# A change to a kernel

A Trainium2 kernel in raw Bass for eight cores. Each change is traced through the code before it is run; then its result is given, and at the end why.

## The inputs

From the reference program:

~~~python
kernel_name = 'mk_seq_preln_d1_jaxref_1024_644334'
def setup_inputs(seed: int = 0):
    np.random.seed(seed)
    _w = jnp.asarray
    def _L0_attn_setup():
        import jax, jax.numpy as jnp
        import numpy as np
        B, S, D = (4, 4096, 1024)
        key = jax.random.key(seed)
        ks = jax.random.split(key, 7)
        scale = 1.0 / np.sqrt(D)
        return {'x': jax.random.normal(ks[0], (B, S, D), dtype=jnp.float32), 'Wk': jax.random.normal(ks[1], (D, D), dtype=jnp.float32) * scale, 'bk': jax.random.normal(ks[2], (D,), dtype=jnp.float32) * scale, 'Wv': jax.random.normal(ks[3], (D, D), dtype=jnp.float32) * scale, 'bv': jax.random.normal(ks[4], (D,), dtype=jnp.float32) * scale, 'Wq': jax.random.normal(ks[5], (D, D), dtype=jnp.float32) * scale, 'bq': jax.random.normal(ks[6], (D,), dtype=jnp.float32) * scale}
    _L0_attn_in = _L0_attn_setup()
    def _L0_ffn_setup():
        import jax, jax.numpy as jnp
        import numpy as np
        MODEL_DIM = 1024
        HIDDEN = 2048
        NUM_GROUPS = 2
        EXPERTS_PER_GP = 4
        NUM_EXPERTS = NUM_GROUPS * EXPERTS_PER_GP
        TOP_K = 2
        B, T = (2, 2048)
        def _swiglu(x):
            a, b = jnp.split(x, 2, axis=-1)
            return jax.nn.silu(a) * b
        key = jax.random.key(seed)
        ks = jax.random.split(key, 7)
        s = 0.02
        return {'x': jax.random.normal(ks[0], (B, T, MODEL_DIM), jnp.float32), 'w_in': jax.random.normal(ks[1], (HIDDEN * 2, MODEL_DIM), jnp.float32) * s, 'w_out': jax.random.normal(ks[2], (MODEL_DIM, HIDDEN), jnp.float32) * s, 'w1': jax.random.normal(ks[3], (HIDDEN * 2, MODEL_DIM), jnp.float32) * s, 'w2': jax.random.normal(ks[4], (NUM_EXPERTS, MODEL_DIM, HIDDEN), jnp.float32) * s, 'wg': jax.random.normal(ks[5], (NUM_GROUPS, MODEL_DIM), jnp.float32) * s, 'we': jax.random.normal(ks[6], (NUM_EXPERTS, MODEL_DIM), jnp.float32) * s, 'gb': jnp.zeros((NUM_GROUPS,), jnp.float32), 'eb': jnp.zeros((NUM_EXPERTS,), jnp.float32)}
    _L0_ffn_in = _L0_ffn_setup()
    _d = {
        "L0_attn_x": _L0_attn_in["x"],
        "L0_attn_Wk": _L0_attn_in["Wk"],
        "L0_attn_bk": _L0_attn_in["bk"],
        "L0_attn_Wv": _L0_attn_in["Wv"],
        "L0_attn_bv": _L0_attn_in["bv"],
        "L0_attn_Wq": _L0_attn_in["Wq"],
        "L0_attn_bq": _L0_attn_in["bq"],
        "L0_ffn_w_in": _L0_ffn_in["w_in"],
        "L0_ffn_w_out": _L0_ffn_in["w_out"],
        "L0_ffn_w1": _L0_ffn_in["w1"],
        "L0_ffn_w2": _L0_ffn_in["w2"],
        "L0_ffn_wg": _L0_ffn_in["wg"],
        "L0_ffn_we": _L0_ffn_in["we"],
        "L0_ffn_gb": _L0_ffn_in["gb"],
        "L0_ffn_eb": _L0_ffn_in["eb"],
    }
    _x0 = _d["L0_attn_x"]
    _d["L0_attn_x"] = jax.random.normal(jax.random.fold_in(jax.random.key(seed), 1), (4, 8192, 1024), dtype=_x0.dtype)
    del _x0
    return _d
~~~

## The kernel

This version passes the check below. Parts that the changes do not touch are left out, as marked.

~~~python
import math
from collections import deque
from contextlib import ExitStack
import numpy as np
import ml_dtypes
import concourse.bass as bass
import concourse.mybir as mybir
from concourse.bass_utils import run_bass_kernel_spmd
F32 = mybir.dt.float32
BF16 = mybir.dt.bfloat16
I32 = mybir.dt.int32
ALU = mybir.AluOpType
ACTF = mybir.ActivationFunctionType
AX = mybir.AxisListType
BF = ml_dtypes.bfloat16
D = 1024
HID = 2048
NE = 8
NCORES = 8
BIG = 1e30
SB0 = 16640
C0 = 1.0 / 32.0
CLASSES = ((0, 1), (0, 2), (0, 3), (1, 3), (1, 2), (2, 3),
           (4, 5), (4, 6), (4, 7), (5, 7), (5, 6), (6, 7))
def _chunkmaj(a, p=128):
    R, C = a.shape
    return np.ascontiguousarray(
        a.reshape(R // p, p, C).transpose(1, 0, 2).reshape(p, (R // p) * C)
    )
def _make_consts():
    N = D
# ... lines 32 to 57 left out
def _pieces_16(w):
    a = w.reshape(16, 128, 8, 128)
    return np.ascontiguousarray(a.transpose(0, 3, 2, 1).reshape(16, 128, 1024))
def build_nc(T=4096, TP=4096):
    assert T == 4096 and TP == 4096
    NT = T // 128
    NPT = TP // 128
    nc = bass.Bass("TRN2", target_bir_lowering=False)
    x_d = nc.dram_tensor("x", [T, D], F32, kind="ExternalInput")
    xp_d = nc.dram_tensor("xp", [TP, D], F32, kind="ExternalInput")
    mask_d = nc.dram_tensor("mask", [128, 1], F32, kind="ExternalInput")
    wk_d = nc.dram_tensor("Wk", [128, 8 * D], F32, kind="ExternalInput")
    wv_d = nc.dram_tensor("Wv", [128, 8 * D], F32, kind="ExternalInput")
    wq_d = nc.dram_tensor("Wq", [128, 8 * D], F32, kind="ExternalInput")
    bk_d = nc.dram_tensor("bk", [128, 8], F32, kind="ExternalInput")
    bv_d = nc.dram_tensor("bv", [128, 8], F32, kind="ExternalInput")
    bq_d = nc.dram_tensor("bq", [128, 8], F32, kind="ExternalInput")
    ft_d = nc.dram_tensor("ft", [128, 4 * D], BF16, kind="ExternalInput")
    gm_d = nc.dram_tensor("gmat", [128, 8 * 512], BF16, kind="ExternalInput")
    id_d = nc.dram_tensor("ident", [128, 128], F32, kind="ExternalInput")
    lt_d = nc.dram_tensor("ltri", [128, 128], F32, kind="ExternalInput")
    wia_d = nc.dram_tensor("w_inT_a", [16, 128, D], F32, kind="ExternalInput")
    wib_d = nc.dram_tensor("w_inT_b", [16, 128, D], F32, kind="ExternalInput")
    w1a_d = nc.dram_tensor("w1T_a", [16, 128, D], F32, kind="ExternalInput")
    w1b_d = nc.dram_tensor("w1T_b", [16, 128, D], F32, kind="ExternalInput")
    wo_d = nc.dram_tensor("w_outT", [128, 16 * D], F32, kind="ExternalInput")
    w2_d = nc.dram_tensor("w2T", [NE, 128, 16 * D], F32, kind="ExternalInput")
    wg_d = nc.dram_tensor("wgT", [128, 80], F32, kind="ExternalInput")
    gb_d = nc.dram_tensor("gbeb", [128, 10], F32, kind="ExternalInput")
    out_d = nc.dram_tensor("out", [T, D], F32, kind="ExternalOutput")
    x1s_d = nc.dram_tensor("x1s", [T, D], F32)
    hi_d = nc.dram_tensor("hi_s", [T, D], BF16)
    hs_d = nc.dram_tensor("hs_s", [NT, 128, 16, 128], BF16)
    y0_d = nc.dram_tensor("y0_s", [T, D], F32)
    rec_d = nc.dram_tensor("rec_s", [T, 16], F32)
    PE, DVE, ACT, SP, PL = nc.tensor, nc.vector, nc.scalar, nc.sync, nc.gpsimd
    with ExitStack() as glob:
        sem = lambda name: glob.enter_context(nc.semaphore(name))
        def at(name, kb, shape, dt):
            return nc.alloc_sbuf_tensor_at(name, shape, dt, offset=SB0 + int(kb * 1024))
        cofs = [204 * 1024]
        def cst(name, shape, dt):
            n = shape[1] * (2 if dt == BF16 else 4)
            o = cofs[0]
            cofs[0] += (n + 31) // 32 * 32
            assert SB0 + cofs[0] <= 229368
            return nc.alloc_sbuf_tensor_at(name, shape, dt, offset=SB0 + o)
# ... lines 105 to 131 left out
        P = [glob.enter_context(nc.psum_tensor(f"P{i}", [128, D], F32)) for i in range(4)]
        hiT = at("hiT", 0, [128, 8 * T], BF16)
# ... lines 134 to 136 left out
        CST = 128
# ... lines 138 to 158 left out
        ss = [sem(f"ss{i}") for i in range(2)]
# ... lines 160 to 170 left out
        sc_k = sem("sc_k")
        sc_v = sem("sc_v")
        sc_cq = sem("sc_cq")
# ... lines 174 to 186 left out
        sv_x1 = sem("sv_x1")
# ... lines 188 to 191 left out
        sc_hT = sem("sc_hT")
        s_hst = [sem(f"s_hst{i}") for i in range(2)]
        with ExitStack() as stA:
# ... lines 195 to 204 left out
            with ExitStack() as stF:
# ... lines 206 to 218 left out
                def wsrc(p, k):
                    return wch[:, (p % 3 * 2 + k) * D:(p % 3 * 2 + k + 1) * D]
                def w_load(p):
                    if p >= 3:
                        PL.wait_ge(sv_w, p - 2)
                    w, jp = divmod(p, 4)
                    for k in range(2):
                        c = jp + 4 * k
                        PL.dma_start(wsrc(p, k), w_ds[w].ap()[:, c * D:(c + 1) * D]
                                     ).then_inc(s_w[p % 3], 16)
                def w_sum(p):
                    ACT.wait_ge(s_w[p % 3], 32 * (p // 3 + 1))
                    for k in range(2):
                        ai = ACT.activation(junk[:, k * D:(k + 1) * D], wsrc(p, k), ACTF.Identity, scale=-1.0 / D,
                                            accum_out=wsum[:, 2 * p + k:2 * p + k + 1])
                    ACT.drain()
                    ACT.nop().then_inc(sc_w, 1)
# ... lines 236 to 273 left out
                def fold_evac(g, ps):
                    w, dc = divmod(g, 8)
                    ACT.wait_ge(st_f, g + 1)
                    dst = wts[w][:, dc * D:(dc + 1) * D].rearrange("p (r e k) -> p e r k", r=2, e=2)
                    src = ps.ap().rearrange("p (e r k) -> p e r k", r=2, e=2)
                    ACT.activation(dst, src, ACTF.Identity,
                                   scale=math.sqrt(2.0) if w == 0 else 1.0).then_inc(sc_f, 1)
                for p in range(3):
                    w_load(p)
# ... lines 283 to 295 left out
                GTOT = NPT + NT
# ... lines 297 to 300 left out
                def xsrc(g):
                    return xf[:, (g % 4) * D:(g % 4 + 1) * D]
                def sp_load(g):
                    if g >= 4:
                        SP.wait_ge(*(done[g - 4] if g - 4 < NPT else (sv_td, g - 3 - NPT)))
                    ap = xp_t[g] if g < NPT else x_t[g - NPT]
                    s = sx[g % 4]
                    cnt_sp[g % 4] += 16
                    ld_need[g] = (s, cnt_sp[g % 4])
                    SP.dma_start(xsrc(g), ap).then_inc(s, 16)
                def d_stats(g):
                    DVE.wait_ge(*ld_need[g])
                    if g >= 4 and done[g - 4][0] is sc_ap:
                        DVE.wait_ge(*done[g - 4])
                    DVE.bn_stats(stats[:, 0:6], xsrc(g)[:, 0:512])
                    DVE.bn_stats(stats[:, 6:12], xsrc(g)[:, 512:1024])
                    DVE.drain()
                    DVE.bn_aggr(aggr[:, 2 * (g % 4):2 * (g % 4) + 2], stats[:, :])
                    DVE.drain()
                    DVE.engine_nop().then_inc(sv_st, 1)
# ... lines 321 to 353 left out
                def a_lnapply(g):
                    r = g % 4
                    t = g - NPT
                    ACT.wait_ge(sv_st, g + 1)
                    if g >= 4 and done[g - 4][0] is sv_ln:
                        ACT.wait_ge(*done[g - 4])
                    if t >= 2:
                        ACT.wait_ge(st_xT, t - 1)
                    ACT.activation(rcol[:, 2 * r + 1:2 * r + 2], aggr[:, 2 * r + 1:2 * r + 2],
                                   ACTF.Ln, bias=eps_c[:, 0:1])
                    ACT.activation(m2c[:, r:r + 1], aggr[:, 2 * r:2 * r + 1], ACTF.Copy, scale=-1.0)
                    ACT.drain()
                    ACT.activation(rcol[:, 2 * r:2 * r + 1], rcol[:, 2 * r + 1:2 * r + 2],
                                   ACTF.Exp, scale=-0.5)
                    ACT.drain()
                    ACT.activation(m2c[:, r:r + 1], m2c[:, r:r + 1], ACTF.Identity,
                                   scale=rcol[:, 2 * r:2 * r + 1], bias=posc[:, 0:1])
                    ACT.drain()
                    dst = xln_all[:, g * D:(g + 1) * D] if t < 0 else xln_b[:, (g % 2) * D:(g % 2 + 1) * D]
                    ACT.activation(dst, xsrc(g), ACTF.Identity,
                                   scale=rcol[:, 2 * r:2 * r + 1], bias=m2c[:, r:r + 1]
                                   ).then_inc(sc_ap, 1)
                    cnt_ln["act"] += 1
                    done[g] = (sc_ap, cnt_ln["act"])
                BANK = [P[i // 2][:, (i % 2) * 512:(i % 2 + 1) * 512] for i in range(8)]
                STREAM = ((0, 0, 512, 0, 0), (0, 512, 1024, 1, 0), (1, 128, 640, 2, 0),
# ... lines 380 to 382 left out
                REST = ((5, 640, 1024, 7, 0), (7, 896, 1024, 7, 384))
# ... lines 384 to 395 left out
                def gram_evac(eng, part):
                    r, a, b, k, o = part
                    f = ACT.copy if eng is ACT else DVE.tensor_copy
                    return f(m_sb[:, r * D + a:r * D + b], BANK[k][:, o:o + b - a])
                def gram_tr(r, k):
# ... lines 401 to 406 left out
                    DVE.tensor_copy(
                        m_sb.ap().rearrange("p (q n) -> p q n", q=8)[:, r + 1:8, r * 128:(r + 1) * 128],
                        b[:, 0:(7 - r) * 128].rearrange("p (q n) -> p q n", n=128)).then_inc(sv_mt, 1)
                def p_trX(t):
                    PE.wait_ge(*done[NPT + t])
                    if t == 0:
                        PE.wait_ge(sv_m, 8)
                    else:
                        PE.wait_ge(sc_k, t)
                    xl = xln_b[:, (t % 2) * D:(t % 2 + 1) * D]
                    for cc in range(8):
                        mi = PE.matmul(ps_kv[:, cc * 128:(cc + 1) * 128],
                                       xl[:, cc * 128:(cc + 1) * 128], id_b[:, :],
                                       start=True, stop=True)
                    mi.then_inc(st_xT, 1)
                def a_evacX(t):
                    ACT.wait_ge(st_xT, t + 1)
                    if t >= 2:
                        ACT.wait_ge(st_v, 2 * (t - 1))
                    ACT.copy(xT_b[:, (t % 2) * D:(t % 2 + 1) * D], ps_kv[:, :]).then_inc(sc_xT, 1)
                def _pj(ps, xt, wt, dc, h):
                    return PE.matmul(ps[:, 512 * h:512 * (h + 1)],
                                     xt[:, dc * 128:(dc + 1) * 128],
                                     wt[:, dc * D + 512 * h: dc * D + 512 * (h + 1)],
                                     start=(dc == 0), stop=(dc == 7))
                def p_projK(t):
                    PE.wait_ge(sc_xT, t + 1)
                    xt = xT_b[:, (t % 2) * D:(t % 2 + 1) * D]
                    for dc in range(8):
                        for h in range(2):
                            mi = _pj(ps_kv, xt, wtk_b, dc, h)
                    mi.then_inc(st_k, 1)
                def p_projQ(t, h):
                    if t >= 1 and h == 0:
                        PE.wait_ge(sc_cq, t)
                    xt = xT_b[:, (t % 2) * D:(t % 2 + 1) * D]
                    for dc in range(8):
                        mi = _pj(ps_q, xt, wtq_b, dc, h)
                    if h == 1:
                        mi.then_inc(st_q, 1)
                def a_evacK(t):
                    ACT.wait_ge(st_k, t + 1)
                    if t >= 1:
                        ACT.wait_ge(sv_kv, t)
                    ACT.copy(kvs_b[:, 0:D], ps_kv[:, :]).then_inc(sc_k, 1)
                def p_projV(t):
                    if t == 0:
                        PE.wait_ge(sv_cr, 1)
                    elif t == 1:
                        PE.wait_ge(sc_v, 2)
                    elif t >= 2:
                        PE.wait_ge(sv_x1, t - 1)
                    xt = xT_b[:, (t % 2) * D:(t % 2 + 1) * D]
                    for h in range(2):
                        for dc in range(8):
                            mi = _pj(ps_id, xt, wtv_b, dc, h)
                        mi.then_inc(st_v, 1)
                def a_evacV(t, h):
                    ACT.wait_ge(st_v, 2 * t + h + 1)
                    ACT.copy(kvs_b[:, D + 512 * h:D + 512 * (h + 1)],
                             ps_id[:, 512 * h:512 * (h + 1)]).then_inc(sc_v, 1)
                def cmul(dst_ap, pa, pb, half=None, conj=False):
                    t1, t2 = prod[:, 0:512], prod[:, 512:1024]
                    t3, t4 = prod[:, 1024:1536], prod[:, 1536:2048]
# ... lines 471 to 487 left out
                    DVE.drain()
                def d_products(t):
                    DVE.wait_ge(sc_v, 2 * t + 1)
                    if t >= 2:
                        DVE.wait_ge(st_cm, t - 1)
                    cmul(kv_b[:, (t % 2) * D:(t % 2 + 1) * D],
                         kvs_b[:, 0:D], kvs_b[:, D:2 * D], (sc_v, 2 * t + 2))
                    DVE.engine_nop().then_inc(sv_kv, 1)
                def p_cum(t):
                    PE.wait_ge(sv_kv, t + 1)
                    if t == 0:
                        PE.wait_ge(sv_cr, 1)
                    else:
                        PE.wait_ge(sc_cc, t)
                        PE.wait_ge(sc_qT, t)
                        if t >= 2:
                            PE.wait_ge(sc_hT, t - 1)
                    kv = kv_b[:, (t % 2) * D:(t % 2 + 1) * D]
                    for h in range(2):
                        PE.matmul(ps_tr[:, 512 * h:512 * (h + 1)], e127[:, :],
                                  cqs_b[:, 512 * h:512 * (h + 1)], start=True, stop=False)
                        mi = PE.matmul(ps_tr[:, 512 * h:512 * (h + 1)], lt_b[:, :],
                                       kv[:, 512 * h:512 * (h + 1)], start=False, stop=True)
                    mi.then_inc(st_cm, 1)
                def a_evacC(t):
                    ACT.wait_ge(st_cm, t + 1)
                    if t >= 1:
                        ACT.wait_ge(sv_q1, t)
                    ACT.copy(cqs_b[:, 0:D], ps_tr[:, :]).then_inc(sc_cc, 1)
                def a_evacQ(t):
                    ACT.wait_ge(st_q, t + 1)
                    if t >= 1:
                        ACT.wait_ge(sv_q1, t)
                    ACT.copy(cq2_b[:, :], ps_q[:, :]).then_inc(sc_cq, 1)
                def d_queried(t):
                    DVE.wait_ge(sc_cc, t + 1)
                    DVE.wait_ge(sc_cq, t + 1)
                    if t >= 1:
                        DVE.wait_ge(sc_nm, t)
                        DVE.wait_ge(st_qT, t)
                    cmul(qd_b[:, :], cqs_b[:, 0:D], cq2_b[:, :], conj=True)
                    DVE.engine_nop().then_inc(sv_q1, 1)
                def a_norm(t):
                    ACT.wait_ge(sv_q1, t + 1)
                    if t >= 1:
                        ACT.wait_ge(sv_sc, t)
                    ACT.activation(sq_f[:, :], qd_b[:, :], ACTF.Square, accum_out=nrm[:, 0:1])
                def a_norm2(t):
                    ACT.drain()
                    ACT.activation(nrm[:, 1:2], nrm[:, 0:1], ACTF.Ln)
                    ACT.drain()
                    ACT.activation(nrm[:, 2:3], nrm[:, 1:2], ACTF.Exp, scale=0.5)
                    ACT.drain()
                    ACT.nop().then_inc(sc_nm, 1)
                def d_qsc(t):
                    r = 2 * (t % 2)
                    DVE.wait_ge(sc_nm, t + 1)
                    DVE.tensor_scalar(nrm[:, 3:4], nrm[:, 2:3], 1e-9, None, ALU.add)
                    DVE.drain()
                    DVE.reciprocal(qsc[:, r:r + 1], nrm[:, 3:4])
                    DVE.drain()
                    DVE.tensor_scalar(qsc[:, r + 1:r + 2], qsc[:, r:r + 1], -1.0, None, ALU.mult)
                    DVE.drain()
                    DVE.engine_nop().then_inc(sv_sc, 1)
                def p_trQ(t):
                    PE.wait_ge(sv_q1, t + 1)
                    PE.wait_ge(sc_cq, t + 1)
                    for cc in range(8):
                        mi = PE.transpose(psA16[:, cc * 128:(cc + 1) * 128],
                                          qd_b[:, cc * 128:(cc + 1) * 128], id_b[:, :])
                    mi.then_inc(st_qT, 1)
                def a_evacQn(t):
                    ACT.wait_ge(st_qT, t + 1)
                    if t >= 1:
                        ACT.wait_ge(st_id, t)
                    ACT.copy(qT_b[:, :], psA16).then_inc(sc_qT, 1)
                def p_idft(t):
                    PE.wait_ge(sc_qT, t + 1)
                    if t == 0:
                        PE.wait_ge(s_gm, 16)
                    if t + 1 < NT:
                        PE.wait_ge(sc_v, 2 * (t + 2))
                    else:
                        PE.wait_ge(sv_x1, t)
                    for h in range(2):
                        for i, fc in enumerate((0, 1, 4, 5)):
                            fc += 2 * h
                            mi = PE.matmul(ps_id[:, 512 * h:512 * (h + 1)],
                                           qT_b[:, fc * 128:(fc + 1) * 128],
                                           gm_b[:, fc * 512:(fc + 1) * 512],
                                           start=(i == 0), stop=(i == 3))
                    mi.then_inc(st_id, 1)
                def d_x1(t):
                    g = NPT + t
                    DVE.wait_ge(st_id, t + 1)
                    if t >= 2:
                        DVE.wait_ge(ss[t % 2], 16 * (t // 2))
                    x1 = x1_sb[:, (t % 2) * D:(t % 2 + 1) * D]
                    DVE.wait_ge(sv_sc, t + 1)
                    r = 2 * (t % 2)
                    ev = ps_id[:, 0:512].rearrange("p (o n) -> p o n", o=1).broadcast_to((128, 2, 512))
                    od = ps_id[:, 512:1024]
                    DVE.scalar_tensor_tensor(x1.rearrange("p (o n) -> p o n", o=2), ev,
                                             qsc[:, r:r + 1],
                                             xsrc(g).rearrange("p (o n) -> p o n", o=2),
                                             ALU.mult, ALU.add)
                    DVE.drain()
                    DVE.scalar_tensor_tensor(x1[:, 0:512], od, qsc[:, r:r + 1], x1[:, 0:512],
                                             ALU.mult, ALU.add)
                    DVE.scalar_tensor_tensor(x1[:, 512:1024], od, qsc[:, r + 1:r + 2],
                                             x1[:, 512:1024], ALU.mult, ALU.add)
                    DVE.drain()
                    DVE.engine_nop().then_inc(sv_x1, 1)
                    DVE.engine_nop().then_inc(sv_td, 1)
                SP.wait_ge(s_w[0], 32)
                for g0 in range(3):
                    sp_load(g0)
# ... lines 605 to 616 left out
                def fold_w(w):
                    for g in range(8 * w, 8 * w + 8):
                        if g >= 4:
                            PE.wait_ge(sc_f, g - 3)
                        fold(g, P[g % 4])
                def evac2(i):
                    for g in (2 * i, 2 * i + 1):
                        fold_evac(g, P[g % 4])
# ... lines 625 to 676 left out
                def diag(dc):
# ... lines 678 to 686 left out
                    mi.then_inc(st_o, 1)
                    DVE.wait_ge(st_o, 1 if dc == 0 else 2 * dc)
                    q = (dc % 2) * 2048
                    for j, (A, B) in enumerate(((0, 0), (1, 1), (0, 1), (1, 0))):
# ... lines 691 to 695 left out
                def osum(dc):
                    PE.wait_ge(sv_m, dc + 1)
                    q = (dc % 2) * 2048
                    for j in range(4):
                        mi = PE.matmul(acc_ps[j], one_b[:, :], hh[:, q + j * 512:q + (j + 1) * 512],
                                       start=(dc == 0), stop=(dc == 7))
                    mi.then_inc(st_o, 1)
# ... lines 703 to 726 left out
            kvs_b = at("kvs_b", 174, [128, 2 * D], BF16)
            x1_sb = at("x1_sb", 182, [128, 2 * D], F32)
            sq_f = at("sq_f", 168, [128, D], F32)
            hi_b = [at("hi0_b", 172, [128, D], BF16), at("hi1_b", 180, [128, D], BF16)]
            cq2_b = at("cq2_b", 178, [128, D], BF16)
            hi_t = hi_d.ap().rearrange("(n p) d -> n p d", p=128)
            def d_st2(t):
                r = t % 2
                x1 = x1_sb[:, r * D:(r + 1) * D]
                DVE.bn_stats(st2[:, 0:6], x1[:, 0:512])
                DVE.bn_stats(st2[:, 6:12], x1[:, 512:1024])
                DVE.drain()
                DVE.bn_aggr(ag2[:, 2 * r:2 * r + 2], st2[:, :])
                DVE.drain()
                DVE.engine_nop().then_inc(sv_l2, 1)
            def a_ln2(t):
                r = t % 2
                ACT.wait_ge(sv_l2, t + 1)
                if t >= 2:
                    ACT.wait_ge(sv_hi, t - 1)
                ACT.activation(rc2[:, 2 * r + 1:2 * r + 2], ag2[:, 2 * r + 1:2 * r + 2],
                               ACTF.Ln, bias=eps_c[:, 0:1])
                ACT.drain()
                ACT.activation(rc2[:, 2 * r:2 * r + 1], rc2[:, 2 * r + 1:2 * r + 2],
                               ACTF.Exp, scale=-0.5)
                ACT.drain()
                ACT.nop().then_inc(sc_l2, 1)
            def d_hi(t):
                r = t % 2
                DVE.wait_ge(sc_l2, t + 1)
                if t >= 2:
                    DVE.wait_ge(s_hst[r], 16 * (t // 2))
                    DVE.wait_ge(st_hT, t - 1)
                DVE.tensor_scalar(hi_b[r][:, :], x1_sb[:, r * D:(r + 1) * D],
                                  ag2[:, 2 * r:2 * r + 1], rc2[:, 2 * r:2 * r + 1],
                                  ALU.subtract, ALU.mult)
                DVE.drain()
                DVE.engine_nop().then_inc(sv_hi, 1)
            def p_trH(t, bank=psB16):
                PE.wait_ge(sv_hi, t + 1)
                PE.wait_ge(sc_cq, min(t + 2, NT))
                r = t % 2
                for cc in range(8):
                    mi = PE.transpose(bank[:, cc * 128:(cc + 1) * 128],
                                      hi_b[r][:, cc * 128:(cc + 1) * 128],
                                      id_b[:, :])
                mi.then_inc(st_hT, 1)
            def a_evacH(t, bank=psB16):
                ACT.wait_ge(st_hT, t + 1)
                ACT.copy(hiT3[:, :, t * 128:(t + 1) * 128],
                         bank.rearrange("p (dc n) -> p dc n", dc=8)).then_inc(sc_hT, 1)
            def sp_hi(t):
                r = t % 2
                SP.wait_ge(sv_hi, t + 1)
                SP.dma_start(hi_t[t], hi_b[r][:, :]).then_inc(s_hst[r], 16)
            def sp_x1(t):
                SP.wait_ge(sv_x1, t + 1)
                SP.dma_start(x1s_t[t, :, :], x1_sb[:, (t % 2) * D:(t % 2 + 1) * D]
                             ).then_inc(ss[t % 2], 16)
            p_trX(0)
            a_evacX(0)
            p_projK(0)
            a_evacK(0)
            p_projQ(0, 0)
            p_projQ(0, 1)
            p_projV(0)
            a_evacV(0, 0)
            a_evacV(0, 1)
            d_products(0)
            for t in range(NT):
                g = NPT + t
                nxt = t + 1 < NT
                if g + 3 < GTOT:
                    sp_load(g + 3)
                p_cum(t)
                a_evacC(t)
                if nxt:
                    p_trX(t + 1)
                    a_evacX(t + 1)
                if t >= 1:
                    p_idft(t - 1)
                a_evacQ(t)
                if nxt:
                    p_projK(t + 1)
                    p_projV(t + 1)
                    p_projQ(t + 1, 0)
                if g + 2 < GTOT:
                    d_stats(g + 2)
                    a_lnapply(g + 2)
                if t >= 1:
                    d_x1(t - 1)
                    d_st2(t - 1)
                    sp_x1(t - 1)
                d_queried(t)
                if nxt:
                    a_evacK(t + 1)
                if t >= 1:
                    a_ln2(t - 1)
                    d_hi(t - 1)
                    sp_hi(t - 1)
                if nxt:
                    a_evacV(t + 1, 0)
                a_norm(t)
                if nxt:
                    a_evacV(t + 1, 1)
                a_norm2(t)
                if t >= 1:
                    p_trH(t - 1)
                    a_evacH(t - 1)
                p_trQ(t)
                a_evacQn(t)
                if nxt:
                    p_projQ(t + 1, 1)
                    d_products(t + 1)
                d_qsc(t)
            p_idft(NT - 1)
            d_x1(NT - 1)
            d_st2(NT - 1)
            a_ln2(NT - 1)
            d_hi(NT - 1)
            SP.wait_ge(sv_x1, NT)
            SP.dma_start(x1s_t[NT - 1, :, :],
                         x1_sb[:, ((NT - 1) % 2) * D:((NT - 1) % 2 + 1) * D]
                         ).then_inc(ss[(NT - 1) % 2], 16)
            sp_hi(NT - 1)
        s_wi = [sem(f"s_wi{i}") for i in range(4)]
        s_wo = sem("s_wo")
        st_s1 = sem("st_s1")
        sc_sil = sem("sc_sil")
        sv_g1 = sem("sv_g1")
        st_y = sem("st_y")
        sv_y = sem("sv_y")
        s_xl = [sem(f"s_xl{i}") for i in range(4)]
        s_yo = [sem(f"s_yo{i}") for i in range(4)]
        st_rt = sem("st_rt")
        sv_rt = sem("sv_rt")
        sc_rt = sem("sc_rt")
        sp_io = sem("sp_io")
        s_rec = sem("s_rec")
        s_rs = sem("s_rs")
        s_ga = [sem(f"s_ga{i}") for i in range(3)]
        st_sT = sem("st_sT")
        sc_sT = sem("sc_sT")
        s_hso = [sem(f"s_hso{i}") for i in range(2)]
        s_hg = [sem(f"s_hg{i}") for i in range(8)]
        s_hs = [sem(f"s_hs{i}") for i in range(4)]
        s_we = [sem(f"s_we{e}") for e in range(NE)]
        sv_t = sem("sv_t")
        s_emp = [sem(f"s_emp{j}") for j in range(4)]
        s_ful = [sem(f"s_ful{j}") for j in range(4)]
        s_fre = [sem(f"s_fre{j}") for j in range(4)]
        s_sc = [sem(f"s_sc{i}") for i in range(4)]
        s_ag = [sem(f"s_ag{i}") for i in range(4)]
        gT = at("gT", 64, [128, 16 * 2048], BF16)
        wo_b = at("wo_b", 128, [128, 16 * D], BF16)
        x1r = at("x1r", 160, [128, 4 * D], F32)
        gat = at("gat", 176, [128, 3 * D], BF16)
        recs = at("recs", 182, [128, NT * 16], F32)
        wir = at("wir", 184, [128, 4 * 2 * D], BF16)
        WS = (4 * D, 6 * D, 0, 2 * D)
        sil = at("sil", 200, [128, 4 * 512], BF16)
        hst = [at(f"hst{i}", 64 + 16 * i, [128, NT * 256], BF16) for i in range(2)]
        wR = at("wR", 0, [128, 160 * 512], BF16)
        hsr = at("hsr", 64, [128, 4 * 2048], BF16)
        acc = at("acc", 160, [128, 4 * D], F32)
        SLOT = [128 * 512, 96 * 512, 0, 32 * 512]
        rofs = [160 * 1024, 176 * 1024]
        def rtile(name, n, dt=F32, late=0):
            o = rofs[late]
            rofs[late] += (n * (2 if dt == BF16 else 4) + 31) // 32 * 32
            assert rofs[late] <= (176, 182)[late] * 1024
            return nc.alloc_sbuf_tensor_at(name, [128, n], dt, offset=SB0 + o)
        def b3(t, k):
            return t.ap().rearrange("p (t k) -> p t k", k=k)
        def bc(ap, k):
            return ap.broadcast_to((128, NT, k))
        gl = b3(rtile("gl", NT * 10), 10)
        gd = rtile("gd", NT * 2)
# ... lines 905 to 936 left out
        cnt = {"v": 0, "c": 0, "t": 0}
        def dv(f, hand=False):
            def run():
                i = f()
                DVE.drain()
                if hand:
                    DVE.engine_nop().then_inc(sv_rt, 1)
            rq.append(run)
            if hand:
                cnt["v"] += 1
            return cnt["v"]
        def build_routing():
            TT, TS, STT = DVE.tensor_tensor, DVE.tensor_scalar, DVE.scalar_tensor_tensor
            RX = AX.X
            def iota(pat, base, mult, n, dst):
                k = len(iotas)
                src = rtile(f"ii{k}", n, I32)
                iotas.append((pat, base, mult, n, src[:, :]))
                dv(lambda: DVE.tensor_copy(dst, src[:, :]))
            rec_f = rec.rearrange("p t k -> p (t k)")
            rq.append(lambda: DVE.wait_ge(st_hT, NT))
# ... lines 958 to 964 left out
            iota([[-1, 8]], 8, 0, 8, desc[:, 0, :])
            def first():
                DVE.wait_ge(st_rt, 1)
                return TT(gl, P[2][:, 0:320].rearrange("p (t k) -> p t k", k=10),
                          gbb.ap().rearrange("p (o k) -> p o k", o=1).broadcast_to((128, NT, 10)),
                          ALU.add)
            dv(first)
            dv(lambda: TT(sel1, gl[:, :, 1:2], gl[:, :, 0:1], ALU.is_gt))
            dv(lambda: TT(gmx, gl[:, :, 1:2], gl[:, :, 0:1], ALU.max))
# ... lines 974 to 981 left out
            dv(lambda: DVE.reduce_max(m8[:, :, 0], msk, axis=RX))
            h1 = dv(lambda: TT(msk, msk, bc(m8, 8), ALU.subtract), hand=True)
            def exps():
                ACT.wait_ge(sv_rt, h1)
                ACT.activation(ge[:, :], gd[:, :], ACTF.Exp)
                ACT.activation(eex_t[:, :], msk_t[:, :], ACTF.Exp)
                ACT.drain()
                ACT.nop().then_inc(sc_rt, 1)
                DVE.wait_ge(sc_rt, 1)
# ... lines 991 to 1014 left out
            def prefix():
                PE.wait_ge(sv_rt, hp)
                PE.matmul(P[2][:, 512:896], lt_b[:, :], cls[:, :], start=True, stop=True)
                PE.matmul(P[3][:, 0:384], one_b[:, :], cls[:, :], start=True, stop=True
                          ).then_inc(st_rt, 1)
                DVE.wait_ge(st_rt, 2)
# ... lines 1021 to 1027 left out
            dv(lambda: DVE.reduce_sum(posf[:, :, 0], scn.ap().rearrange("p (k t) -> p t k", k=12), axis=RX))
            hs_ = dv(lambda: TS(pos_i[:, :], posf[:, :, 0], -1.0, None, ALU.add), hand=True)
            def scatter():
                PL.wait_ge(sv_rt, hs_)
                for t in range(NT):
                    PL.indirect_dma_start(
                        rec_d[:, :], bass.IndirectOffsetOnAxis(ap=pos_i[:, t:t + 1], axis=0),
                        rec[:, t, :], None, bounds_check=bnd, oob_is_err=True
                    ).then_inc(s_rec, 16)
                SP.wait_ge(s_rec, 16 * NT)
                SP.dma_start(b3(recs, 16), rec_d.ap().rearrange("(t p) k -> p t k", p=128)
                             ).then_inc(s_rs, 16)
            rq.append(scatter)
            cnt["pos"] = hs_
            rq.append(None)
            recs3 = b3(recs, 16)
            rq.append(lambda: DVE.wait_ge(s_rs, 16))
            cnt["tok"] = dv(lambda: DVE.tensor_copy(tok_i[:, :], recs3[:, :, 0]), hand=True)
            hn = dv(lambda: TS(b3(ind, 8), recs3[:, :, 1:9], 0.0, None, ALU.is_gt), hand=True)
            def totals():
                PE.wait_ge(sv_rt, hn)
                PE.wait_ge(sv_y, 16)
                PE.matmul(P[3][:, 512:768], one_b[:, :], ind[:, :], start=True, stop=True
                          ).then_inc(st_rt, 1)
                DVE.wait_ge(st_rt, 3)
            rq.append(totals)
            need3 = b3(need, 8)
            code3 = code.ap().rearrange("p (t j) -> p t j", j=4)
            dv(lambda: TS(need[:, :], P[3][:, 512:768], 0.5, None, ALU.is_gt))
            dv(lambda: STT(code3, need3[:, :, 4:8], 2.0, need3[:, :, 0:4], ALU.mult, ALU.add))
            dv(lambda: TT(tmp[:, :], need[:, :], tcol[:, :], ALU.mult))
            dv(lambda: DVE.tensor_reduce(fe[:, 0:8], tmp.ap().rearrange("p (t e) -> p e t", e=8),
                                         axis=RX, op=ALU.max))
            cnt["fin"] = dv(lambda: DVE.tensor_copy(fl[:, :], fe[:, :]), hand=True)
        def pump(n):
            for _ in range(n):
                if rq and rq[0] is not None:
                    rq.popleft()()
        build_routing()
        RFIN, RTOK, RPOS = cnt["fin"], cnt["tok"], cnt["pos"]
        def s1_end(gi):
            return 4 * (gi + 1) if gi < 32 else 128 + 8 * (gi - 31)
        def w_load(gi):
            s = gi % 4
            if gi >= 4:
                PL.wait_ge(st_s1, s1_end(gi - 4))
            hc = gi % 16
            pa, pb = (wia_d, wib_d) if gi < 32 else (w1a_d, w1b_d)
            PL.dma_start(wir[:, WS[s]: WS[s] + D], pa.ap()[hc]).then_inc(s_wi[s], 16)
            PL.dma_start(wir[:, WS[s] + D: WS[s] + 2 * D], pb.ap()[hc]).then_inc(s_wi[s], 16)
        def ab_step(gi, k, rhs, dst, first):
            s = gi % 4
            pa = P[0][:, (k % 2) * 512:(k % 2 + 1) * 512]
            pb = P[1][:, (k % 2) * 512:(k % 2 + 1) * 512]
            if first:
                PE.wait_ge(s_wi[s], 32 * (gi // 4 + 1))
            if k >= 2:
                PE.wait_ge(sv_g1, k - 1)
            for dc in range(8):
                PE.matmul(pa, wir[:, WS[s] + dc * 128: WS[s] + (dc + 1) * 128], rhs(dc),
                          start=(dc == 0), stop=(dc == 7))
            for dc in range(8):
                mi = PE.matmul(pb, wir[:, WS[s] + D + dc * 128: WS[s] + D + (dc + 1) * 128],
                               rhs(dc), start=(dc == 0), stop=(dc == 7))
            mi.then_inc(st_s1, 1)
            sl = sil[:, (k % 4) * 512:(k % 4 + 1) * 512]
            ACT.wait_ge(st_s1, k + 1)
            ACT.activation(sl, pa, ACTF.Silu).then_inc(sc_sil, 1)
            DVE.wait_ge(sc_sil, k + 1)
            dst(sl, pb).then_inc(sv_g1, 1)
        def gates():
            PE.wait_ge(s_cst, CST)
            for t in range(NT):
                for dc in range(8):
                    mi = PE.matmul(P[2][:, 10 * t:10 * t + 10],
                                   hiT[:, dc * T + t * 128: dc * T + (t + 1) * 128],
                                   wg_b[:, dc * 10:(dc + 1) * 10],
                                   start=(dc == 0), stop=(dc == 7))
            mi.then_inc(st_rt, 1)
        x1t_d = x1s_d.ap().rearrange("(n p) d -> n p d", p=128)
        y0_t = y0_d.ap().rearrange("(n p) d -> n p d", p=128)
        def x1_load(m):
            s = m % 4
            if m >= 4:
                SP.wait_ge(s_yo[s], 16 * (m // 4))
            SP.dma_start(x1r[:, s * D:(s + 1) * D], x1t_d[m]).then_inc(s_xl[s], 16)
        def y_tile(m):
            ps = P[2 + m % 2]
            s = m % 4
            i = m % 16
            if m == 0:
                PE.wait_ge(s_wo, 32)
                PE.wait_ge(sv_rt, RPOS)
            if i == 0:
                PE.wait_ge(sv_g1, 64 * (m // 16 + 1))
            if m >= 2:
                PE.wait_ge(sv_y, m - 1)
            for hc in range(16):
                for h in range(2):
                    mi = PE.matmul(ps[:, 512 * h:512 * (h + 1)],
                                   gT[:, hc * 2048 + i * 128: hc * 2048 + (i + 1) * 128],
                                   wo_b[:, hc * D + 512 * h: hc * D + 512 * (h + 1)],
                                   start=(hc == 0), stop=(hc == 15))
            mi.then_inc(st_y, 1)
            DVE.wait_ge(st_y, m + 1)
            DVE.wait_ge(s_xl[s], 16 * (m // 4 + 1))
            DVE.tensor_add(x1r[:, s * D:(s + 1) * D], x1r[:, s * D:(s + 1) * D], ps[:, :]
                           ).then_inc(sv_y, 1)
            SP.wait_ge(sv_y, m + 1)
            SP.dma_start(y0_t[m], x1r[:, s * D:(s + 1) * D]).then_inc(s_yo[s], 16)
        def gather(t):
            s = t % 3
            if t >= 3:
                PL.wait_ge(st_sT, t - 2)
            PL.indirect_dma_start(
                gat[:, s * D:(s + 1) * D], None, hi_d[:, :],
                bass.IndirectOffsetOnAxis(ap=tok_i[:, t:t + 1], axis=0),
                bounds_check=bnd, oob_is_err=True).then_inc(s_ga[s], 16)
        def sorted_tr(t):
            s = t % 3
            b = P[t % 4 // 2][:, (t % 2) * 512:(t % 2 + 1) * 512].bitcast(BF16)
            PE.wait_ge(s_ga[s], 16 * (t // 3 + 1))
            if t == 0:
                PE.wait_ge(sv_g1, 128)
            if t >= 4:
                PE.wait_ge(sc_sT, t - 3)
            for cc in range(8):
                mi = PE.transpose(b[:, cc * 128:(cc + 1) * 128],
                                  gat[:, s * D + cc * 128: s * D + (cc + 1) * 128], id_b[:, :])
            mi.then_inc(st_sT, 1)
            ACT.wait_ge(st_sT, t + 1)
            ACT.copy(hiT3[:, :, t * 128:(t + 1) * 128],
                     b.rearrange("p (dc n) -> p dc n", dc=8)).then_inc(sc_sT, 1)
        PL.wait_ge(sv_cr, 1)
        for gi in range(2):
            w_load(gi)
        PL.wait_ge(sv_hi, NT)
        PL.wait_ge(st_id, NT)
        for pat, base, mult, n, dst in iotas:
            PL.iota(dst, pat, base=base, channel_multiplier=mult).then_inc(sp_io, 1)
        for r in range(2):
            PL.wait_ge(ss[r], 16 * (NT // 2))
            PL.wait_ge(s_hst[r], 16 * (NT // 2))
        w_load(2)
        for h2 in range(2):
            PL.dma_start(wo_b[:, h2 * 8 * D:(h2 + 1) * 8 * D],
                         wo_d.ap()[:, h2 * 8 * D:(h2 + 1) * 8 * D]).then_inc(s_wo, 16)
        PE.wait_ge(sc_qT, NT)
        PE.wait_ge(sc_hT, NT - 1)
        PE.wait_ge(sc_k, NT)
        for c in range(2):
            for hc in range(16):
                gi = c * 16 + hc
                w_load(gi + 3)
                for nb in range(4):
                    k = gi * 4 + nb
                    o = c * 2048 + nb * 512
                    go = hc * 2048 + nb * 512
                    if gi == 16 and nb == 0:
                        DVE.wait_ge(st_y, 16)
                    ab_step(gi, k, lambda dc: hiT[:, dc * T + o: dc * T + o + 512],
                            lambda sl, pb: DVE.tensor_mul(gT[:, go:go + 512], sl, pb), nb == 0)
                    if gi >= 1:
                        pump(2)
                if gi == 0:
                    p_trH(NT - 1, P[2][:, 0:512].bitcast(BF16))
                    a_evacH(NT - 1, P[2][:, 0:512].bitcast(BF16))
                    PE.wait_ge(sc_hT, NT)
                    gates()
            pump(1000)
            if c == 0:
                rq.popleft()
                SP.wait_ge(sv_rt, RPOS)
                for m in range(3):
                    x1_load(m)
            else:
                PL.wait_ge(sv_rt, RTOK)
                for t in range(3):
                    gather(t)
            for i in range(16):
                m = c * 16 + i
                if m + 3 < NT:
                    x1_load(m + 3)
                y_tile(m)
                if c == 1:
                    for t in (2 * i, 2 * i + 1):
                        sorted_tr(t)
                        if t + 3 < NT:
                            gather(t + 3)
        def e_load(e):
            o = SLOT[e % 4]
            for h2 in range(2):
                PL.dma_start(wR[:, o + h2 * 8 * D: o + (h2 + 1) * 8 * D],
                             w2_d.ap()[e, :, h2 * 8 * D:(h2 + 1) * 8 * D]).then_inc(s_we[e], 16)
        def hs_load(t):
            s = t % 4
            if t >= 4:
                SP.wait_ge(sv_t, t - 3)
            if t % 4 == 0:
                SP.wait_ge(s_hg[t // 4], 16)
            SP.dma_start(hsr[:, s * 2048:(s + 1) * 2048],
                         hs_d.ap()[t].rearrange("p h n -> p (h n)")).then_inc(s_hs[s], 16)
        def acc_load(t):
            s = t % 4
            if t >= 4:
                PL.wait_ge(s_sc[s], 16 * (t // 4))
            PL.indirect_dma_start(
                acc[:, s * D:(s + 1) * D], None, y0_d[:, :],
                bass.IndirectOffsetOnAxis(ap=tok_i[:, t:t + 1], axis=0),
                bounds_check=bnd, oob_is_err=True).then_inc(s_ag[s], 16)
        PE.wait_ge(sc_sT, NT)
        for hc in range(16):
            gi = 32 + hc
            if gi + 3 < 48:
                w_load(gi + 3)
            if hc == 0:
                PL.wait_ge(st_y, NT)
                e_load(0)
                e_load(1)
            pr = hc // 2
            h3 = hst[pr % 2].ap().rearrange("p (t h n) -> p t h n", t=NT, h=2)
            for nb in range(8):
                k = 128 + hc * 8 + nb
                if hc == 0 and nb == 0:
                    DVE.wait_ge(st_y, NT)
                if hc % 2 == 0 and nb == 0 and pr >= 2:
                    DVE.wait_ge(s_hso[pr % 2], 16 * (pr // 2))
                r4 = lambda ap: ap.rearrange("p (t n) -> p t n", n=128)
                ab_step(gi, k, lambda dc: hiT[:, dc * T + nb * 512: dc * T + (nb + 1) * 512],
                        lambda sl, pb: DVE.tensor_mul(h3[:, nb * 4:nb * 4 + 4, hc % 2, :],
                                                      r4(sl), r4(pb)), nb == 0)
                if hc == 15:
                    SP.wait_ge(sv_g1, k + 1)
                    SP.dma_start(
                        hs_d.ap()[4 * nb:4 * nb + 4, :, 14:16, :].rearrange("t p h n -> p t (h n)"),
                        hst[1].ap().rearrange("p (t n) -> p t n", t=NT)[:, 4 * nb:4 * nb + 4, :]
                    ).then_inc(s_hg[nb], 16)
                    if nb == 4:
                        SP.wait_ge(s_hso[0], 64)
                        SP.wait_ge(s_hso[1], 48)
                        for t in range(3):
                            hs_load(t)
            if hc == 12:
                for s in range(4):
                    PL.wait_ge(s_yo[s], 16 * (NT // 4))
                for t in range(3):
                    acc_load(t)
            if hc % 2 == 1 and hc < 15:
                SP.wait_ge(sv_g1, 128 + 8 * (hc + 1))
                SP.dma_start(hs_d.ap()[:, :, hc - 1:hc + 1, :].rearrange("t p h n -> p t (h n)"),
                             hst[pr % 2].ap().rearrange("p (t n) -> p t n", t=NT)
                             ).then_inc(s_hso[pr % 2], 16)
# ... lines 1280 to 1324 left out
        def visits(eng, one, codes, t):
            eng.reg_load(codes, code[0:1, 4 * t:4 * t + 4])
            for j in range(4):
                with eng.If_ne(codes[j], 0):
                    with eng.If_ne(codes[j], 2):
                        one(t, j)
                    with eng.If_ne(codes[j], 1):
                        one(t, j + 4)
                    eng.end_ifs()
                eng.end_ifs()
        PE.wait_ge(sv_y, NT)
        PE.wait_ge(sv_g1, 256)
        for t in range(NT):
            if t + 3 < NT:
# ... lines 1339 to 1355 left out
        for s in range(4):
            SP.wait_ge(s_sc[s], 16 * (NT // 4))
        for e in range(NE):
            SP.wait_ge(s_we[e], 32)
    return nc
def kernel(L0_attn_x, L0_attn_Wk, L0_attn_bk, L0_attn_Wv, L0_attn_bv,
           L0_attn_Wq, L0_attn_bq, L0_ffn_w_in, L0_ffn_w_out, L0_ffn_w1,
           L0_ffn_w2, L0_ffn_wg, L0_ffn_we, L0_ffn_gb, L0_ffn_eb):
    Bsz, S, _ = L0_attn_x.shape
    T = S // 2
    xf = np.ascontiguousarray(np.asarray(L0_attn_x, dtype=np.float32)).reshape(Bsz * S, D)
    consts = _make_consts()
    def colmaj(v):
        return np.ascontiguousarray(np.asarray(v, dtype=np.float32).reshape(8, 128).T)
# ... lines 1370 to 1412 left out
~~~

## The check

Each version is built for the chip and then run in the instruction-level simulator with its race detector on. The run must end, and the outputs must be finite and agree with the reference within bounds. A version can fail by a data race, a semaphore race, a deadlock, NaN or inf, wrong values, a read of memory that it has not written, or a refusal by the build. The simulator fills memory that was never written with NaN and refuses most reads of bytes that still belong to an earlier tile.

## Change 1, to the kernel above

~~~diff
--- before.py
+++ after.py
@@ -793,62 +793,45 @@
             a_evacV(0, 0)
             a_evacV(0, 1)
             d_products(0)
-            for t in range(NT):
+            for t in range(NT - 1):
                 g = NPT + t
-                nxt = t + 1 < NT
                 if g + 3 < GTOT:
                     sp_load(g + 3)
                 p_cum(t)
                 a_evacC(t)
-                if nxt:
-                    p_trX(t + 1)
-                    a_evacX(t + 1)
+                p_trX(t + 1)
+                a_evacX(t + 1)
                 if t >= 1:
                     p_idft(t - 1)
                 a_evacQ(t)
-                if nxt:
-                    p_projK(t + 1)
-                    p_projV(t + 1)
-                    p_projQ(t + 1, 0)
+                p_projK(t + 1)
+                p_projV(t + 1)
+                p_projQ(t + 1, 0)
                 if g + 2 < GTOT:
                     d_stats(g + 2)
                     a_lnapply(g + 2)
                 if t >= 1:
+                    d_qsc(t - 1)
                     d_x1(t - 1)
                     d_st2(t - 1)
                     sp_x1(t - 1)
                 d_queried(t)
-                if nxt:
-                    a_evacK(t + 1)
+                a_evacK(t + 1)
                 if t >= 1:
                     a_ln2(t - 1)
                     d_hi(t - 1)
                     sp_hi(t - 1)
-                if nxt:
-                    a_evacV(t + 1, 0)
+                a_evacV(t + 1, 0)
+                a_evacV(t + 1, 1)
                 a_norm(t)
-                if nxt:
-                    a_evacV(t + 1, 1)
-                a_norm2(t)
                 if t >= 1:
                     p_trH(t - 1)
                     a_evacH(t - 1)
                 p_trQ(t)
                 a_evacQn(t)
-                if nxt:
-                    p_projQ(t + 1, 1)
-                    d_products(t + 1)
-                d_qsc(t)
-            p_idft(NT - 1)
-            d_x1(NT - 1)
-            d_st2(NT - 1)
-            a_ln2(NT - 1)
-            d_hi(NT - 1)
-            SP.wait_ge(sv_x1, NT)
-            SP.dma_start(x1s_t[NT - 1, :, :],
-                         x1_sb[:, ((NT - 1) % 2) * D:((NT - 1) % 2 + 1) * D]
-                         ).then_inc(ss[(NT - 1) % 2], 16)
-            sp_hi(NT - 1)
+                a_norm2(t)
+                p_projQ(t + 1, 1)
+                d_products(t + 1)
         s_wi = [sem(f"s_wi{i}") for i in range(4)]
         s_wo = sem("s_wo")
         st_s1 = sem("st_s1")
@@ -1075,10 +1058,11 @@
             pa, pb = (wia_d, wib_d) if gi < 32 else (w1a_d, w1b_d)
             PL.dma_start(wir[:, WS[s]: WS[s] + D], pa.ap()[hc]).then_inc(s_wi[s], 16)
             PL.dma_start(wir[:, WS[s] + D: WS[s] + 2 * D], pb.ap()[hc]).then_inc(s_wi[s], 16)
-        def ab_step(gi, k, rhs, dst, first):
+        def ab_banks(k):
+            return [b[:, (k % 2) * 512:(k % 2 + 1) * 512] for b in (P[1:3] if k < 4 else P[0:2])]
+        def ab_pe(gi, k, rhs, first):
             s = gi % 4
-            pa = P[0][:, (k % 2) * 512:(k % 2 + 1) * 512]
-            pb = P[1][:, (k % 2) * 512:(k % 2 + 1) * 512]
+            pa, pb = ab_banks(k)
             if first:
                 PE.wait_ge(s_wi[s], 32 * (gi // 4 + 1))
             if k >= 2:
@@ -1090,11 +1074,23 @@
                 mi = PE.matmul(pb, wir[:, WS[s] + D + dc * 128: WS[s] + D + (dc + 1) * 128],
                                rhs(dc), start=(dc == 0), stop=(dc == 7))
             mi.then_inc(st_s1, 1)
+        def ab_act(k):
             sl = sil[:, (k % 4) * 512:(k % 4 + 1) * 512]
             ACT.wait_ge(st_s1, k + 1)
-            ACT.activation(sl, pa, ACTF.Silu).then_inc(sc_sil, 1)
+            ACT.activation(sl, ab_banks(k)[0], ACTF.Silu).then_inc(sc_sil, 1)
+        def ab_dve(k, dst):
             DVE.wait_ge(sc_sil, k + 1)
-            dst(sl, pb).then_inc(sv_g1, 1)
+            dst(sil[:, (k % 4) * 512:(k % 4 + 1) * 512], ab_banks(k)[1]).then_inc(sv_g1, 1)
+        def ab_step(gi, k, rhs, dst, first):
+            ab_pe(gi, k, rhs, first)
+            ab_act(k)
+            ab_dve(k, dst)
+        def s_rhs(k):
+            o = k // 64 * 2048 + k % 4 * 512
+            return lambda dc: hiT[:, dc * T + o: dc * T + o + 512]
+        def s_dst(k):
+            go = k // 4 % 16 * 2048 + k % 4 * 512
+            return lambda sl, pb: DVE.tensor_mul(gT[:, go:go + 512], sl, pb)
         def gates():
             PE.wait_ge(s_cst, CST)
             for t in range(NT):
@@ -1172,24 +1168,64 @@
         for h2 in range(2):
             PL.dma_start(wo_b[:, h2 * 8 * D:(h2 + 1) * 8 * D],
                          wo_d.ap()[:, h2 * 8 * D:(h2 + 1) * 8 * D]).then_inc(s_wo, 16)
+        z = NT - 1
+        p_cum(z)
+        a_evacC(z)
+        p_idft(z - 1)
+        a_evacQ(z)
+        PE.wait_ge(sc_k, NT)
+        PE.wait_ge(sc_cq, NT)
+        PE.wait_ge(sc_hT, z - 1)
+        ab_pe(0, 0, s_rhs(0), True)
+        ab_pe(0, 1, s_rhs(1), False)
+        d_qsc(z - 1)
+        d_x1(z - 1)
+        d_st2(z - 1)
+        sp_x1(z - 1)
+        ab_act(0)
+        a_ln2(z - 1)
+        ab_dve(0, s_dst(0))
+        d_queried(z)
+        d_hi(z - 1)
+        sp_hi(z - 1)
+        ab_act(1)
+        a_norm(z)
+        ab_dve(1, s_dst(1))
+        ab_pe(0, 2, s_rhs(2), False)
+        p_trH(z - 1)
+        a_evacH(z - 1)
+        p_trQ(z)
+        a_evacQn(z)
+        a_norm2(z)
+        ab_act(2)
+        d_qsc(z)
+        ab_dve(2, s_dst(2))
+        ab_pe(0, 3, s_rhs(3), False)
+        p_idft(z)
+        ab_act(3)
+        ab_dve(3, s_dst(3))
+        d_x1(z)
+        d_st2(z)
+        a_ln2(z)
+        d_hi(z)
+        sp_x1(z)
+        sp_hi(z)
         PE.wait_ge(sc_qT, NT)
-        PE.wait_ge(sc_hT, NT - 1)
-        PE.wait_ge(sc_k, NT)
+        PE.wait_ge(sc_hT, z)
         for c in range(2):
             for hc in range(16):
                 gi = c * 16 + hc
                 w_load(gi + 3)
                 for nb in range(4):
                     k = gi * 4 + nb
-                    o = c * 2048 + nb * 512
-                    go = hc * 2048 + nb * 512
                     if gi == 16 and nb == 0:
                         DVE.wait_ge(st_y, 16)
-                    ab_step(gi, k, lambda dc: hiT[:, dc * T + o: dc * T + o + 512],
-                            lambda sl, pb: DVE.tensor_mul(gT[:, go:go + 512], sl, pb), nb == 0)
                     if gi >= 1:
+                        ab_step(gi, k, s_rhs(k), s_dst(k), nb == 0)
+                    if gi >= 2:
                         pump(2)
-                if gi == 0:
+                if gi == 1:
+                    PE.wait_ge(sv_g1, 4)
                     p_trH(NT - 1, P[2][:, 0:512].bitcast(BF16))
                     a_evacH(NT - 1, P[2][:, 0:512].bitcast(BF16))
                     PE.wait_ge(sc_hT, NT)
~~~

### Trace

1. Hunks in order.
- Hunk 1: the tile loop stops at NT-2 = 30 and the `nxt` guards go. `d_qsc` moves to the next trip, before `d_x1(t-1)`. `a_evacV(t+1, 1)` moves before `a_norm(t)`, and `a_norm2` after `a_evacQn`. The tail for tile 31 is removed. Touched: nrm, qsc, kvs_b, sv_sc, sc_nm.
- Hunks 2 and 3: `ab_step` splits into `ab_pe`, `ab_act` and `ab_dve`. `ab_banks` gives P[1], P[2] for k<4 and P[0], P[1] after. `s_rhs` and `s_dst` compute the hiT and gT offsets.
- Hunk 4: a block for z = 31 outside stA is interleaved with k = 0..3. Waits on sc_k, sc_cq and sc_hT change. The final transpose, its evacuation and `gates` move to gi 1, and pumping starts at gi 2.

2. Moved `d_qsc`, trip t=1. `d_qsc(0)` waits `sc_nm >= 1`, raised by `a_norm2(0)` at the end of ACT's trip 0. It writes qsc slot 0, drains and raises sv_sc to 1. `d_x1(0)` then waits `sv_sc >= 1`. ACT's `a_norm(1)` waits `sv_sc >= 1`, so nrm is not overwritten while `d_qsc(0)` reads column 2. At t=15 the numbers are sc_nm 15, sv_sc 15 and qsc slot 0 (tile 14). The last loop trip, t=30, runs `d_qsc(29)`; 30 and 31 fall to the z block, so sv_sc reaches 32 there.

3. Does delaying `a_norm2` let qd_b be overwritten? `d_queried(t)` waits `sc_nm >= t` and `st_qT >= t`. `a_norm2` begins with `ACT.drain()`, so the Square read and its accumulator write are over when sc_nm rises. That holds with the evacuations placed between.

4. Does a cycle arise in a trip? For t=15:
- DVE: `d_products(15)` (previous trip), `d_stats`, `d_qsc(14)`, `d_x1(14)`, `d_st2(14)`, `d_queried(15)`, `d_hi(14)`, `d_products(16)`.
- ACT: evacC, evacX(16), evacQ, lnapply, evacK(16), ln2(14), evacV(16) twice, norm, evacH(14), evacQn(15), norm2.
- PE: cum, trX(16), idft(14), projK, projV(16), projQ h0, trH(14), trQ(15), projQ h1.

`p_projV(16)` waits `sv_x1 >= 15`, from `d_x1(14)`, which needs st_id 15 from the earlier idft and sc_nm 15 from the previous trip. Thus evacV, now ahead of `a_norm`, needs nothing behind it on ACT. `p_trQ(15)` needs sv_q1 16, and `d_queried(15)` needs only sc_cc 16, sc_cq 16, sc_nm 15 and st_qT 15. evacQn waits st_id 15, already issued. No cycle.

5. Is kvs_b overwritten early by the moved V half? `a_evacK(t+1)` precedes on ACT and waits `sv_kv >= t+1`, so `d_products(t)` has finished. Its V source in ps_id is complete at `st_v >= 2*(t+1)+2`.

6. Loop trips lost with the shorter range: for t=31, g+3 and g+2 exceed GTOT, so no load or stat is lost. x1 stores in the loop cover tiles 0..29, and the block adds `sp_x1(z-1)` and `sp_x1(z)`: 32 stores, 16 per semaphore. `sp_hi` likewise. The PL waits of `16 * (NT // 2)` are met.

7. z block, PE. `p_cum(31)` needs sv_kv 32, sc_cc 31, sc_qT 31, sc_hT 30, all raised by loop instructions. `p_idft(30)` needs sc_qT 31 and sc_v 64. `ab_pe(0,0)` needs sc_k 32, sc_cq 32, sc_hT 30 and s_wi[0] 32; PL issues `w_load(0)` after only sv_cr. `ab_pe(0,2)` needs sv_g1 1, `p_trH(30)` needs sv_hi 31, `p_trQ(31)` needs sv_q1 32, `ab_pe(0,3)` needs sv_g1 2, and `p_idft(31)` needs sc_qT 32 and sv_x1 31.

8. z block, DVE and ACT against that. DVE `ab_dve(0)` needs sc_sil 1 from `ab_act(0)`, whose predecessor is evacQ(31). `d_queried(31)` follows; ACT `a_ln2(30)` needs sv_l2 31 from `d_st2(30)`, before it. `a_norm(31)` needs sv_q1 32 and sv_sc 31. `ab_dve(1)` needs `ab_act(1)`, ahead of `a_norm(31)`. `d_qsc(31)` needs sc_nm 32, from `a_norm2(31)`, behind evacQn(31), which needs `p_trQ(31)`; PE reaches it after `ab_pe(0,2)`, which needs only sv_g1 1. `ab_dve(3)` needs `ab_act(3)` and `ab_pe(0,3)`, before `p_idft(31)`; `d_x1(31)` follows. ss[1] and s_hst[1] need 240 from 15 earlier stores. No cycle.

9. PSUM. The aliases ps_kv, ps_q, ps_tr and ps_id sit in omitted lines. Could P[1] or P[2] be live at k=0? The printed waits show psA16 and psB16 belong to ps_tr: `p_cum` waits sc_qT and sc_hT, while `p_projQ(t,1)`, issued right after `p_trQ`, waits neither. The old code wrote P[0] and P[1] without waiting for the last `d_x1`, so ps_id is P[2] or P[3]. The new waits sc_k and sc_cq fit P[1], P[2] being ps_kv and ps_q, with P[0] ps_tr and P[3] ps_id. Under that map both users are evacuated; this is inference.

10. Bank hand-over. k=2 uses the banks of k=0 after sv_g1 1; k=3 those of k=1 after sv_g1 2. k=4 writes P[1] bank half 0 as pb, last read by ACT for k=2; sv_g1 >= 3 implies sc_sil 3. k=5 waits sv_g1 4. P[0] at k=4 is guarded by `sc_qT >= 32` and `sc_hT >= 31`, covering psA16 and psB16. P[2] at gi 1 is guarded by `PE.wait_ge(sv_g1, 4)`. The Trainium skill's PSUM page asks for guarding by bank and quadrant, which these waits do.

11. Offsets: k=67 gives o = 2048+1536, go = 1536 (hc 0); old c=1, hc=0, nb=3 gives the same. k=0..3 read hiT columns 0..2047, tiles 0..15, long evacuated; `a_evacH(30)` writes columns 3840..3967, disjoint.

12. Early SBUF writes. gT for k=0..3 covers 4096 bytes at 64..68 KiB, and sil covers 200..204 KiB, both now written before tile 31 finishes. Is something live there? Printed placements (hiT 0..64, sq_f 168, hi0 172, kvs_b 174, cq2_b 178, hi1 180, x1_sb 182..190, wir slots 0 and 1 at 192..200, constants 204+) do not collide. xf, prod, gm_b, qT_b and xT_b are placed in omitted lines. This remains open, without evidence of a fault.

13. wir slot 2 occupies 184..188 inside x1_sb; PL waits sv_hi 32 and both ss at 256 before `w_load(2)`. Closed. The iotas over hi0_b's neighbourhood wait st_id 32, after `p_trH(30)` in PE order, and the tensor engine page says matmuls complete in program order.

14. Routing. The first pumped item waits `st_hT >= 32`; its producer is at the end of gi 1 and pumping starts in gi 2, so DVE cannot block the producer. `pump(1000)` still drains the list before `y_tile(0)`.

15. Names outside stA: the second `w_load` rebinds the name, but the z block calls only stage helpers. Semaphores come from `glob`, and the old code already used `hi_b` there.

16. Weighing: every printed wait has an earlier producer and every reuse a guard. The riskiest access is the k=0..3 output into P[1], P[2] and gT beside tile 31; the PSUM part closes by `PE.wait_ge(sc_k, NT)` and `PE.wait_ge(sc_cq, NT)`, while the gT and sil addresses rest on unseen placements. A pass is forecast, with a data race as the remaining risk.

Verdict before the run: it passes the check (chance of passing: 76 in 100).

### Result

The version passed the check. It also gave the right result on a Trainium2 chip.

## Why change 1 passed

A near version failed with a data race:

~~~text
PsumBankConflict: PSUM bank conflict (core 0): Activation READ(P2) and the earlier PE WRITE(P2) both use PSUM bank 4, partitions 0-31, and nothing orders them: the earlier instruction is PE instruction #3435 and engine Activation is only synchronized with PE instructions through #3415.
Prior Instruction I-8794 :  PE Matmult out=[dt.float32@P2_set:[[1024, 128], [1, 512]]] in=[dt.bfloat16@hiT_70_set+12288:[[32768, 128], [1, 512]], dt.bfloat16@wir_8698_set+5504:[[8192, 128], [1, 128]]] start_tensor_calc=False stop_tensor_calc=False tile_size=(128, 128) tile_position=(0, 0) 
[cut]
~~~

From that version to this one:

~~~diff
--- before.py
+++ after.py
@@ -1175,4 +1175,5 @@
         a_evacQ(z)
         PE.wait_ge(sc_k, NT)
+        PE.wait_ge(sc_cq, NT)
         PE.wait_ge(sc_hT, z - 1)
         ab_pe(0, 0, s_rhs(0), True)
~~~

The easiest place to break was `ab_pe(0, 0, s_rhs(0), True)`. `ab_banks` gives P[1], P[2] for k < 4, so PE starts new matmuls there while ACT may still be emptying tile 31's projections.

The near version differs by one line, `PE.wait_ge(sc_cq, NT)`. Its message names a PE write to P2, bank 4, reading `hiT_70_set+12288` and `wir_8698_set+5504`. With T = 4096 and WS[0] + D = 5120, that is dc = 3 of the pb group of k = 0. The ACT read of P2 is not named; likely it is `a_evacQ(z)`, which copies `ps_q`. Its increment takes sc_cq to 32 = NT, so the added wait puts the evacuation before k = 0; k = 1, in the other half, follows it too. `PE.wait_ge(sc_k, NT)` does the same for `a_evacK(31)`.

In the kernel before the change the stage after the tile loop first wrote P[0] and P[1]; P[2] came later, in `p_trH(NT - 1, P[2]...)`, whose own `PE.wait_ge(sc_cq, min(t + 2, NT))` asks for 32. In the near version `p_trH(z - 1)` asks for the same 32, but after `ab_pe(0, 2)`.

The rule comes from the message and agrees with the Trainium skill's PSUM page: two engines on one bank and quadrant must be ordered.

The trace in hindsight. The forecast was right. Steps 9 and 16 decided it, naming the sc_k and sc_cq waits as the guards for P[1] and P[2]. The alias map in step 9 was inferred from waits, since the `ps_*` lines are left out; the near message supports `ps_q` in P[2], while the rest of the map stays inferred.

Step 14, "`pump(1000)` still drains the list before `y_tile(0)`", is false: `pump` stops at the `None` marker, and the later items run in c = 1. Step 15, "calls only stage helpers", is loose: the block also calls `ab_pe`, `ab_act`, `ab_dve`, `s_rhs` and `s_dst`. None of them calls `w_load`, so its conclusion stands.

Step 12's doubt about unseen placements is settled for this run: no overlap was reported, and the chip result was right.

To carry over. When matmuls of a later stage are moved ahead of the previous stage's tail, check for each PSUM bank they write that PE first waits on the last evacuation of that bank; a wait inside a helper issued afterwards comes too late.
